# A change to a kernel

A Trainium2 kernel in raw Bass. Each change is traced through the code before it is run; then its result is given, and at the end why.

## The inputs

From the reference program:

~~~python
kernel_name = 'mk_xattn_seq_d1_seqx_r8_0a319d'
_drawn_inputs = setup_inputs
def setup_inputs(seed: int=0):
    np.random.seed(seed)
    _w = jnp.asarray
    def _rec_inputs():
        import jax
        import jax.numpy as jnp
        _rk = jax.random.key(seed)
        x = -0.0002928 + 1 * jax.random.normal(jax.random.fold_in(_rk, 1), (128, 64, 128), jnp.float32)
        _lenS = 64 - jax.random.randint(jax.random.fold_in(_rk, 7), (128,), 0, max(1, 64 // 4) + 1, jnp.int32)
        _lenS2 = 64 - jax.random.randint(jax.random.fold_in(_rk, 8), (128,), 0, max(1, 64 // 4) + 1, jnp.int32)
        _ctx_1024P = jax.random.normal(jax.random.fold_in(_rk, 11), (128, 16, 128), jnp.float32)
        _ctx_1024c = jax.random.dirichlet(jax.random.fold_in(_rk, 511), 0.3 * jnp.ones((16,), jnp.float32), (128, 64))
        _ctx_1024t = jnp.einsum('bsk,bkd->bsd', _ctx_1024c, _ctx_1024P)
        _ctx_1024t = _ctx_1024t * jax.lax.rsqrt(jnp.mean(jnp.square(_ctx_1024t)) + 1e-12) * 0.953939
        ctx_1024 = -1.39393e-06 + 0.999914 * (_ctx_1024t + 0.3 * jax.random.normal(jax.random.fold_in(_rk, 611), (128, 64, 128), jnp.float32))
        return (x, ctx_1024)
    x, ctx_1024 = _rec_inputs()
    def _L0_xattn_setup():
        import jax, jax.numpy as jnp
        import numpy as np
        DIM = 128
        HEADS = 16
        HEAD_DIM = DIM // HEADS
        SCALE = HEAD_DIM ** (-0.5)
        EPS = 1e-05
        key = jax.random.key(seed)
        ks = jax.random.split(key, 12)
        b, n, d = (2, 256, DIM)
        s = d ** (-0.5)
        return {'x': jax.random.normal(ks[0], (b, n, d), jnp.float32), 'context': jax.random.normal(ks[1], (b, n, d), jnp.float32), 'Wq': jax.random.normal(ks[2], (d, d), jnp.float32) * s, 'bq': jnp.zeros((d,), jnp.float32), 'Wk': jax.random.normal(ks[3], (d, d), jnp.float32) * s, 'bk': jnp.zeros((d,), jnp.float32), 'Wv': jax.random.normal(ks[4], (d, d), jnp.float32) * s, 'bv': jnp.zeros((d,), jnp.float32), 'Wo': jax.random.normal(ks[5], (d, d), jnp.float32) * s, 'bo': jnp.zeros((d,), jnp.float32), 'gamma': jnp.ones((d,), jnp.float32), 'beta': jnp.zeros((d,), jnp.float32)}
    _L0_xattn_all = _L0_xattn_setup()
    _L0_xattn_in = {k: v for k, v in _L0_xattn_all.items() if k in ('Wq', 'bq', 'Wk', 'bk', 'Wv', 'bv', 'Wo', 'bo', 'gamma', 'beta')}
    del _L0_xattn_all
    return {'x': x, 'ctx_1024': ctx_1024, 'L0_xattn_Wq': _L0_xattn_in['Wq'], 'L0_xattn_bq': _L0_xattn_in['bq'], 'L0_xattn_Wk': _L0_xattn_in['Wk'], 'L0_xattn_bk': _L0_xattn_in['bk'], 'L0_xattn_Wv': _L0_xattn_in['Wv'], 'L0_xattn_bv': _L0_xattn_in['bv'], 'L0_xattn_Wo': _L0_xattn_in['Wo'], 'L0_xattn_bo': _L0_xattn_in['bo'], 'L0_xattn_gamma': _L0_xattn_in['gamma'], 'L0_xattn_beta': _L0_xattn_in['beta']}
def setup_inputs(seed=0):
    import zlib
    import numpy as np
    out = dict(_drawn_inputs(seed))
    spreads = {'L0_xattn_bq': (0.0, 0.327),
     'L0_xattn_bk': (0.0, 0.8),
     'L0_xattn_bv': (0.0, 0.1),
     'L0_xattn_bo': (0.0, 0.1),
     'L0_xattn_gamma': (1.0, 0.2),
     'L0_xattn_beta': (0.0, 0.1)}
    factors = {}
    for name, (base, spread) in spreads.items():
        noise = np.random.default_rng([zlib.crc32(name.encode()), seed]).standard_normal(out[name].shape)
        drawn = base * np.exp(spread * noise) if base else spread * noise
        out[name] = jnp.asarray(drawn.astype(out[name].dtype))
    for name, factor in factors.items():
        out[name] = (out[name] * factor).astype(out[name].dtype)
    return out
~~~

## The kernel

This version passes the check below. Lines that stand in the diff are not repeated here, as marked.

~~~python
from contextlib import ExitStack
import concourse.bass as bass
from concourse import mybir
F32 = mybir.dt.float32
BF16 = mybir.dt.bfloat16
ALU = mybir.AluOpType
ACT = mybir.ActivationFunctionType
AX_X = mybir.AxisListType.X
P = 128
BATCHES = 128
SEQ = 64
HEADS = 16
HD = P // HEADS
PAIRS = HEADS // 2
EPS = 1e-5
SCALE = HD ** -0.5
CB = 8
T = CB * SEQ
CHUNKS = BATCHES // CB
TILES = T // P
RING = 3
# ... lines 22 to 29 stand in the diff
HALF = PAIRS // 2
class Chunk:
    def __init__(self, turn, base):
        self.turn, self.base = turn, base
        self.ring = base % RING
    def next(self, n):
        return Chunk(self.turn, self.base + n)
    def exists(self):
        return not isinstance(self.turn, int) or 0 <= self.base < CHUNKS
    def has(self, back):
        return self.next(-back).exists()
    def times(self, per, plus=0):
        return self.turn * (per * RING) + (per * self.base + plus)
    def ring_times(self, per, plus=0):
        return self.turn * per + (per * (self.base // RING) + plus)
def if_exists(c, do, *args):
# ... lines 46 to 59 stand in the diff
    x_v = x.rearrange("(c t p) d -> p c t d", p=P, t=TILES)
    out_v = out.rearrange("(c t p) d -> p c t d", p=P, t=TILES)
    with ExitStack() as ctx:
        def sb(name, shape, dt=F32):
            return ctx.enter_context(nc.sbuf_tensor(name, shape, dt))
        def bank(name, dt=F32):
            return ctx.enter_context(nc.psum_tensor(name, [P, 512 if dt == F32 else 1024], dt))
        def sem(name):
            return ctx.enter_context(nc.semaphore(name))
        wq_s, wk_s, wv_s, wo_s = (sb(n, [P, P]) for n in ("wq_s", "wk_s", "wv_s", "wo_s"))
        bqk_s = sb("bqk_s", [P, 2])
        bv_s = sb("bv_s", [P, P])
        bo_s = sb("bo_s", [P, P])
        gamma_s = sb("gamma_s", [P, P])
        beta_s = sb("beta_s", [P, P])
        ident_s = sb("ident_s", [P, P], BF16)
        den_mask_s = sb("den_mask_s", [P, 2, 32])
# ... lines 77 to 93 stand in the diff
        minus_half, quarter = sb("minus_half", [P, TILES]), sb("quarter", [P, TILES])
        mean_sum = sb("mean_sum", [P, TILES])
        mean_diff = sb("mean_diff", [P, TILES])
        dev_sum = sb("dev_sum", [P, TILES])
        diff_sq = sb("diff_sq", [P, TILES])
        neg_mean = sb("neg_mean", [P, TILES])
        scaled_dev = sb("scaled_dev", [P, TILES])
        var4 = sb("var4", [P, TILES])
        var_eps = sb("var_eps", [P, TILES])
        rstd = sb("rstd", [P, TILES])
        shift = sb("shift", [P, TILES])
        row_banks = [bank(f"row_bank{i}") for i in range(2)]
        key_banks = [bank(f"key_bank{i}") for i in range(2)]
        pv_bank = bank("pv_bank")
        den_bank = bank("den_bank")
# ... lines 109 to 115 stand in the diff
        v_zeroed = sem("v_zeroed")
        half_set = sem("half_set")
        bias_product = sem("bias_product")
        bias_ready = sem("bias_ready")
        xT_loaded = [sem(f"xT_loaded{r}") for r in range(RING)]
        cT_loaded = [sem(f"cT_loaded{r}") for r in range(RING)]
        x_loaded = [sem(f"x_loaded{r}") for r in range(RING)]
        projected = [sem("q_projected"), sem("k_projected")]
        v_projected = sem("v_projected")
        hi_ready = [sem("q_hi_ready"), sem("k_hi_ready")]
        rest_ready = [sem("q_rest_ready"), sem("k_rest_ready")]
        mid_ready = [sem("q_mid_ready"), sem("k_mid_ready")]
        lo_ready = [sem("q_lo_ready"), sem("k_lo_ready")]
        parts_written = [sem("q_parts_written"), sem("k_parts_written")]
        stack_loaded = [sem(f"stack_loaded{r}") for r in range(RING)]
        v_placed = sem("v_placed")
        rows_scored = sem("rows_scored")
        rows_maxed = sem("rows_maxed")
        max_step = sem("max_step")
        max_split = sem("max_split")
        max_turned = sem("max_turned")
        maxT_ready = sem("maxT_ready")
        maxT_written = sem("maxT_written")
        max_loaded = [sem(f"max_loaded{r}") for r in range(RING)]
# ... lines 140 to 145 stand in the diff
        out_projected = sem("out_projected")
        x_biased = sem("x_biased")
        y_ready = sem("y_ready")
        moments_ready = sem("moments_ready")
        norm_step = sem("norm_step")
        norm_ready = sem("norm_ready")
        normed = sem("normed")
        scaled = sem("scaled")
        out_ready = sem("out_ready")
        stored = [sem(f"stored{r}") for r in range(RING)]
        const_loads = [(wq_s, wq), (wk_s, wk), (bqk_s, bqk), (wv_s, wv), (ident_s, ident),
                       (wo_s, wo), (bv_s, bv_cols), (bo_s, bo), (gamma_s, gamma), (beta_s, beta)]
        CONSTS = 16 * (len(const_loads) + 1)
        block = ctx.enter_context(nc.Block())
        @block.sync
        def _(sp):
            def load_turned(c):
                if c.has(RING):
# ... lines 164 to 174 stand in the diff
                    sp.wait_ge(ready[i], c.times(1, 1))
                    at = t if i == 0 else PARTS - 1 - t
                    sp.dma_start(part_dram[c.ring, i, at].rearrange("d e hp x -> (e hp) d x"),
                                 parts[i][t][:, :]).then_inc(parts_written[i], 16)
            def load_stack(c, i):
# ... lines 180 to 209 stand in the diff
                sp.dma_start(dst[:], src[:]).then_inc(consts_loaded, 16)
            sp.dma_start(den_mask_s[:, :, :], den_mask[:]).then_inc(consts_loaded, 16)
            for r in range(RING):
                sp.wait_ge(stack_zeroed, r + 1)
# ... lines 214 to 232 stand in the diff
        @block.tensor
        def _(pe):
# ... lines 235 to 257 stand in the diff
                if u == 0:
                    pe.wait_ge(stack_loaded[c.ring], c.ring_times(STACK_LOADS, STACK_LOADS))
                if u >= 2 or c.has(1):
                    pe.wait_ge(rows_maxed, c.times(UNITS, u - 1))
                for b in range(2):
                    for j in range(HALF):
                        hp, batch = half * HALF + j, 2 * b2 + b
                        mm = pe.matmul(row_banks[u % 2][b * SEQ:(b + 1) * SEQ, j * 2 * SEQ:(j + 1) * 2 * SEQ],
                                       q_stack[c.ring][0:STACK, hp, batch * SEQ:(batch + 1) * SEQ],
                                       k_stack[c.ring][0:STACK, hp, batch, :, :].rearrange("r e s -> r (e s)"),
                                       start=True, stop=True)
                mm.then_inc(rows_scored, 1)
            def turn_max(c):
                if c.next(1).exists():
                    pe.wait_ge(v_placed, c.next(1).times(4, 4))
                pe.wait_ge(max_split, c.times(1, 1))
                for g in range(2):
                    src = max_parts[:, 2 * g:2 * g + 2, :, :, :].rearrange("p b hp e t -> p (b hp e t)")
                    dst = misc1[0:2 * PAIRS * MAX_ROWS, g * 64:(g + 1) * 64].bitcast(BF16)
                    mm = pe.transpose(dst, src, ident_s[:, :])
# ... lines 278 to 284 stand in the diff
                    pe.wait_ge(exp_done, c.times(CB, b - 1))
                for hp in range(PAIRS):
                    mm = pe.matmul(key_banks[b % 2][:, hp * SEQ:(hp + 1) * SEQ],
                                   k_stack[c.ring][0:FULL, hp, b, :, :].rearrange("r e s -> r (e s)"),
                                   q_stack[c.ring][0:FULL, hp, b * SEQ:(b + 1) * SEQ],
                                   start=True, stop=True)
                mm.then_inc(keys_scored, 1)
            def weigh_v(c, b):
# ... lines 293 to 309 stand in the diff
                                       probs[:, 2 * g + odd, :, :].rearrange("p b s -> p (b s)"),
                                       start=(odd == 0), stop=(odd == 1))
# ... lines 312 to 318 stand in the diff
                                   start=True, stop=True)
                mm.then_inc(out_projected, 1)
            pe.wait_ge(consts_loaded, CONSTS)
            pe.matmul(den_bank[:, 0:P], bv_s[:, :], wo_s[:, :], start=True, stop=True).then_inc(bias_product, 1)
            pe.wait_ge(bias_ready, 1)
# ... lines 324 to 357 stand in the diff
        def _(act):
            def take_hi(c, i):
                act.wait_ge(projected[i], c.times(1, 1))
                if c.has(1):
                    act.wait_ge(parts_written[i], c.times(16 * PARTS))
                act.activation(parts[i][0][:, :], (misc0, misc1)[i][:, :], ACT.Identity,
                               bias=bqk_s[:, i:i + 1], scale=1.0).then_inc(hi_ready[i], 1)
# ... lines 365 to 384 stand in the diff
                    if c.has(1):
                        act.wait_ge(den_done, c.times(1))
                act.activation(probs[:, :, b, :], key_banks[b % 2][:, :].rearrange("p (hp s) -> p hp s", s=SEQ),
                               ACT.Exp, scale=SCALE).then_inc(exp_done, 1)
# ... lines 389 to 423 stand in the diff
            def take_rest(c, i):
                dve.wait_ge(hi_ready[i], c.times(1, 1))
                if c.has(1):
                    dve.wait_ge(lo_ready[i], c.times(1))
                dve.scalar_tensor_tensor(out=rest[i][:, :], in0=(misc0, misc1)[i][:, :],
                                         scalar=bqk_s[:, i:i + 1], in1=parts[i][0][:, :],
                                         op0=ALU.add, op1=ALU.subtract).then_inc(rest_ready[i], 1)
            def invert_sums(c, half):
                dve.wait_ge(den_done, c.times(1, 1))
                if c.has(1):
                    dve.wait_ge(attn_ready, c.times(1))
                at = slice(half * T // 2, (half + 1) * T // 2)
# ... lines 436 to 452 stand in the diff
                hi, mid, lo = (max_parts[:, :, :, :, t] for t in range(PARTS))
                dve.wait_ge(rows_maxed, c.times(UNITS, UNITS))
                if c.has(1):
                    dve.wait_ge(max_turned, c.times(1))
                dve.tensor_copy(hi, neg_max[:, :, :, :]).then_inc(max_step, 1)
                dve.wait_ge(max_step, c.times(3, 1))
                dve.tensor_tensor(max_rest[:, :, :, :], neg_max[:, :, :, :], hi, ALU.subtract).then_inc(max_step, 1)
                dve.wait_ge(max_step, c.times(3, 2))
                dve.tensor_copy(mid, max_rest[:, :, :, :]).then_inc(max_step, 1)
                dve.wait_ge(max_step, c.times(3, 3))
                dve.tensor_tensor(lo, max_rest[:, :, :, :], mid, ALU.subtract).then_inc(max_split, 1)
            def add_residual(c):
                dve.wait_ge(out_projected, c.times(1, 1))
                dve.wait_ge(x_biased, c.times(1, 1))
                x_now = x_s[:, c.ring, :, :].rearrange("p t d -> p (t d)")
                dve.tensor_tensor(x_now, misc0[:, :], x_now, ALU.add).then_inc(y_ready, 1)
            def moments(c):
                dve.wait_ge(y_ready, c.times(1, 1))
                if c.has(1):
                    dve.wait_ge(norm_ready, c.times(1))
                for t in range(TILES):
                    i = dve.bn_stats(stats[:, t, :], x_s[:, c.ring, t, :])
                i.then_inc(moments_ready, 1)
            dve.memset(k_stack[0][:, :, :, :, :], 0.0).then_inc(stack_zeroed, 1)
            dve.wait_ge(bias_product, 1)
# ... lines 478 to 491 stand in the diff
        @block.gpsimd
        def _(pool):
            def take_lo(c, i):
                pool.wait_ge(mid_ready[i], c.times(1, 1))
                if c.has(1):
                    pool.wait_ge(parts_written[i], c.times(16 * PARTS))
                pool.tensor_tensor(parts[i][2][:, :], rest[i][:, :], parts[i][1][:, :],
                                   ALU.subtract).then_inc(lo_ready[i], 1)
            def add_bias(c):
                pool.wait_ge(x_loaded[c.ring], c.ring_times(16, 16))
                x_now = x_s[:, c.ring, :, :]
                pool.tensor_tensor(x_now, x_now, bo_s[:, :].unsqueeze(1).broadcast_to([P, TILES, P]),
                                   ALU.add).then_inc(x_biased, 1)
            def norm_factors(c):
                steps = 7
                mean0, dev0, mean1, dev1 = (stats[:, :, k] for k in (1, 2, 4, 5))
                pool.wait_ge(moments_ready, c.times(1, 1))
                pool.tensor_tensor(mean_sum[:, :], mean0, mean1, ALU.add).then_inc(norm_step, 1)
                pool.tensor_tensor(mean_diff[:, :], mean0, mean1, ALU.subtract).then_inc(norm_step, 1)
                pool.tensor_tensor(dev_sum[:, :], dev0, dev1, ALU.add).then_inc(norm_step, 1)
                pool.wait_ge(norm_step, c.times(steps, 3))
                pool.tensor_tensor(diff_sq[:, :], mean_diff[:, :], mean_diff[:, :], ALU.mult)
                pool.tensor_scalar(neg_mean[:, :], mean_sum[:, :], -0.5, None, ALU.mult)
                pool.tensor_scalar(scaled_dev[:, :], dev_sum[:, :], 4.0 / P, 4 * EPS, ALU.mult,
                                   ALU.add).then_inc(norm_step, 1)
                pool.wait_ge(norm_step, c.times(steps, 4))
                pool.tensor_tensor(var4[:, :], scaled_dev[:, :], diff_sq[:, :], ALU.add).then_inc(norm_step, 1)
                pool.wait_ge(norm_step, c.times(steps, 5))
                pool.tensor_tensor(var_eps[:, :], var4[:, :], quarter[:, :], ALU.mult).then_inc(norm_step, 1)
                pool.wait_ge(norm_step, c.times(steps, 6))
                if c.has(1):
                    pool.wait_ge(normed, c.times(1))
                pool.tensor_tensor(rstd[:, :], var_eps[:, :], minus_half[:, :], ALU.pow).then_inc(norm_step, 1)
# ... lines 525 to 531 stand in the diff
                pool.wait_ge(scaled, c.times(1, 1))
                pool.tensor_tensor(o_now, o_now, beta_s[:, :].unsqueeze(1).broadcast_to([P, TILES, P]),
                                   ALU.add).then_inc(out_ready, 1)
            for r in range(1, RING):
                pool.wait_ge(stack_zeroed, r)
                pool.memset(k_stack[r][:, :, :, :, :], 0.0).then_inc(stack_zeroed, 1)
            for r in range(RING):
                pool.memset(v_cols[r][:, :, :, :], 0.0).then_inc(v_zeroed, 1)
            pool.memset(minus_half[:, :], -0.5).then_inc(half_set, 1)
            pool.memset(quarter[:, :], 0.25).then_inc(half_set, 1)
            pool.wait_ge(half_set, 2)
# ... lines 543 to 556 stand in the diff
    import numpy as np
    from concourse import bacc
    from concourse.bass_utils import run_bass_kernel_spmd
    def rows(a):
        return np.ascontiguousarray(np.asarray(a).reshape(BATCHES * SEQ, P))
    def turned(a):
        return np.ascontiguousarray(rows(a).T)
    def by_member(a):
        a = np.asarray(a)
        return np.ascontiguousarray(np.moveaxis(a.reshape(*a.shape[:-1], PAIRS, 2, HD), -2, -3).reshape(a.shape))
    def in_all_rows(a):
        return np.ascontiguousarray(np.broadcast_to(np.asarray(a)[None, :], (P, P)))
    bf16 = ml_dtypes.bfloat16
    den_mask = np.zeros((2, SEQ, 2, 2, 2, HD), np.float32)
    max_ones = np.zeros((2, PARTS, PAIRS, CB, 2, SEQ), bf16)
    for e in range(2):
        for odd in range(2):
            den_mask[e, :, odd, odd, e, :] = 1
        max_ones[e, :, :, :, e, :] = 1
    arrays = {
        "xT": turned(x), "cT": turned(ctx_1024), "x": rows(x),
        "wq": by_member(L0_xattn_Wq), "wk": by_member(L0_xattn_Wk),
        "wv": np.asarray(L0_xattn_Wv), "wo": np.asarray(L0_xattn_Wo),
        "bqk": np.ascontiguousarray(np.stack([by_member(L0_xattn_bq), by_member(L0_xattn_bk)], 1)),
        "bo": in_all_rows(L0_xattn_bo), "bv_cols": np.ascontiguousarray(in_all_rows(L0_xattn_bv).T),
        "gamma": in_all_rows(L0_xattn_gamma), "beta": in_all_rows(L0_xattn_beta),
        "ident": np.eye(P, dtype=bf16), "den_mask": den_mask.reshape(P, 2, 32),
        "max_ones": max_ones.reshape(MAX_ROWS, PAIRS * CB * 2 * SEQ),
    }
    nc = bacc.Bacc("TRN2", target_bir_lowering=False, num_devices=1)
    args = [nc.dram_tensor(f"{n}_dram", a.shape, mybir.dt.from_np(a.dtype), kind="ExternalInput").ap()
            for n, a in arrays.items()]
    out = nc.dram_tensor("out_dram", [BATCHES * SEQ, P], F32, kind="ExternalOutput").ap()
    xattn_program(nc, *args, out)
    r = run_bass_kernel_spmd(nc, [{f"{n}_dram": a for n, a in arrays.items()}], core_ids=[0])
    return r.results[0]["out_dram"].reshape(BATCHES, SEQ, P)
~~~

## The check

Each version is built for the chip and then run in the instruction-level simulator with its race detector on. The run must end, and the outputs must be finite and agree with the reference within bounds. A version can fail by a data race, a semaphore race, a deadlock, NaN or inf, wrong values, a read of memory that it has not written, or a refusal by the build. The simulator fills memory that was never written with NaN and refuses most reads of bytes that still belong to an earlier tile. The race detector takes semaphore waits and drains, with what follows from them, as order. Queue order serves between TensorE's matmuls and transposes, except in the row-tile case below; on another engine it does not order a compute instruction's write after an earlier compute instruction's read, whatever the distance. It also counts as data races, when nothing orders them, two engines on one PSUM bank and 32-partition quadrant, reads included; two matmuls from different row tiles of one tiling mode into one bank and quadrant; and two Pool instructions in which different Q7 cores both read or both write the same 16 partitions, the cores being counted from each operand's start partition. A wait on an engine's compute instruction covers its earlier compute instructions. Most reads of SBUF or PSUM bytes last written under another tensor's name are refused, padding included.

## Change 1, to the kernel above

~~~diff
--- before.py
+++ after.py
@@ -22,8 +22,8 @@
 PARTS = 3
 RUNS = [(0, 3), (3, 2), (5, 1)]
 PRODUCTS = 6
-MEMBER_ROWS = PRODUCTS * HD
-STACK = 2 * MEMBER_ROWS
+PART_ROWS = HD * 2
+STACK = PRODUCTS * PART_ROWS
 MAX_ROWS = 2 * PARTS
 FULL = STACK + MAX_ROWS
 UNITS = CB
@@ -46,14 +46,14 @@
     if c.exists():
         do(c, *args)
 def slots(eng, slot):
-    first = RING + 1
+    first = RING
     full = (CHUNKS - RING - first) // RING
     for n in range(-2, first):
         slot(Chunk(0, n))
     with eng.Fori(0, full) as turn:
         for r in range(RING):
             slot(Chunk(turn, first + r))
-    for n in range(first + full * RING, CHUNKS + 1):
+    for n in range(first + full * RING, CHUNKS + 2):
         slot(Chunk(0, n))
 def xattn_program(nc, xT, cT, x, wq, wk, wv, wo, bqk, bo, bv_cols, gamma, beta, ident, den_mask,
                   max_ones, out):
@@ -77,17 +77,17 @@
         xT_s = sb("xT_s", [P, RING, T])
         cT_s = sb("cT_s", [P, RING, T])
         x_s = sb("x_s", [P, RING, TILES, P])
-        o_s = sb("o_s", [P, RING, TILES, P])
         parts = [[sb(f"part{i}{t}", [P, T], BF16) for t in range(PARTS)] for i in range(2)]
         rest = [sb(f"rest{i}", [P, T]) for i in range(2)]
         q_stack = [sb(f"q_stack{r}", [P, PAIRS, T], BF16) for r in range(RING)]
         k_stack = [sb(f"k_stack{r}", [P, PAIRS, CB, 2, SEQ], BF16) for r in range(RING)]
-        v_cols = [sb(f"v_cols{r}", [P, CB, PAIRS, 32]) for r in range(RING)]
+        v_cols = [sb(f"v_cols{r}", [P, 2, CB // 2, PAIRS, 32]) for r in range(RING)]
         probs = sb("probs", [P, PAIRS, CB, SEQ])
         neg_max = sb("neg_max", [P, CB // 2, PAIRS, 2])
         max_rest = sb("max_rest", [P, CB // 2, PAIRS, 2])
         max_parts = sb("max_parts", [P, CB // 2, PAIRS, 2, PARTS], BF16)
         maxT = sb("maxT", [P, 2, P], BF16)
+        pv_s = sb("pv_s", [P, T])
         recip = sb("recip", [P, T])
         attnT = sb("attnT", [P, T])
         stats = sb("stats", [P, TILES, 6])
@@ -109,7 +109,7 @@
         misc0 = bank("misc0")
         misc1 = bank("misc1")
         part_dram = nc.dram_tensor("part_dram", [RING, 2, PARTS, HD, 2, PAIRS, T], BF16, kind="Internal").ap()
-        max_dram = nc.dram_tensor("max_dram", [PAIRS, MAX_ROWS, CB // 2, P], BF16, kind="Internal").ap()
+        max_dram = nc.dram_tensor("max_dram", [2, PAIRS * MAX_ROWS, 2 * P], BF16, kind="Internal").ap()
         consts_loaded = sem("consts_loaded")
         ones_loaded = sem("ones_loaded")
         stack_zeroed = sem("stack_zeroed")
@@ -140,6 +140,7 @@
         keys_scored = sem("keys_scored")
         exp_done = sem("exp_done")
         pv_done = sem("pv_done")
+        pv_copied = sem("pv_copied")
         den_done = sem("den_done")
         recip_done = sem("recip_done")
         attn_ready = sem("attn_ready")
@@ -164,11 +165,11 @@
                     sp.wait_ge(projected[0], c.times(1, 1 - RING))
                 sp.dma_start(xT_s[:, c.ring, :], xT[:, bass.ds(c.times(T), T)]).then_inc(xT_loaded[c.ring], 16)
                 if c.has(RING):
-                    sp.wait_ge(v_projected, c.times(2, 2 * (1 - RING)))
+                    sp.wait_ge(v_projected, c.times(1, 1 - RING))
                 sp.dma_start(cT_s[:, c.ring, :], cT[:, bass.ds(c.times(T), T)]).then_inc(cT_loaded[c.ring], 16)
             def load_x(c):
                 if c.has(RING):
-                    sp.wait_ge(normed, c.times(1, 1 - RING))
+                    sp.wait_ge(stored[c.ring], c.ring_times(16))
                 sp.dma_start(x_s[:, c.ring, :, :], x_v[:, c.times(1), :, :]).then_inc(x_loaded[c.ring], 16)
             def write_parts(c, i):
                 for t, ready in enumerate((hi_ready, mid_ready, lo_ready)):
@@ -180,30 +181,28 @@
                 sp.wait_ge(parts_written[i], c.times(16 * PARTS, 16 * PARTS))
                 if not isinstance(c.turn, int) or c.base < RING:
                     sp.wait_ge(stack_zeroed, RING)
-                rows_dram = part_dram[c.ring, i].rearrange("t d e hp x -> e (t d) (hp x)")
-                for e in range(2):
-                    for first, n in RUNS:
-                        row = e * MEMBER_ROWS + first * HD
-                        at = 0 if i == 0 else (PARTS - n) * HD
-                        src = rows_dram[e, at:at + n * HD, :]
-                        if i == 0:
-                            dst = q_stack[c.ring][row:row + n * HD, :, :].rearrange("r hp x -> r (hp x)")
-                        else:
-                            dst = k_stack[c.ring][row:row + n * HD, :, :, e, :].rearrange("r hp b s -> r (hp b) s")
-                            src = src.rearrange("r (hb s) -> r hb s", s=SEQ)
-                        sp.dma_start(dst, src).then_inc(stack_loaded[c.ring], 16)
+                rows_dram = part_dram[c.ring, i].rearrange("t d e hp x -> (t d e) (hp x)")
+                for first, n in RUNS:
+                    row, end = first * PART_ROWS, (first + n) * PART_ROWS
+                    if i == 0:
+                        sp.dma_start(q_stack[c.ring][row:end, :, :].rearrange("r hp x -> r (hp x)"),
+                                     rows_dram[0:n * PART_ROWS, :]).then_inc(stack_loaded[c.ring], 16)
+                        continue
+                    for e in range(2):
+                        src = rows_dram[(PARTS - n) * PART_ROWS + e:PARTS * PART_ROWS:2, :]
+                        sp.dma_start(k_stack[c.ring][row + e:end:2, :, :, e, :].rearrange("r hp b s -> r (hp b) s"),
+                                     src.rearrange("r (hb s) -> r hb s", s=SEQ)).then_inc(stack_loaded[c.ring], 16)
             def move_max(c):
                 sp.wait_ge(maxT_ready, c.times(1, 1))
-                rows = max_dram.rearrange("hp r b x -> (hp r) b x")
-                for b in range(CB // 2):
-                    p0 = (b % 2) * PAIRS * MAX_ROWS
-                    sp.dma_start(rows[:, b, :], maxT[p0:p0 + PAIRS * MAX_ROWS, b // 2, :]).then_inc(maxT_written, 16)
-                sp.wait_ge(maxT_written, c.times(16 * CB // 2, 16 * CB // 2))
-                sp.dma_start(q_stack[c.ring][STACK:FULL, :, :],
-                             max_dram.rearrange("hp r b x -> r hp (b x)")).then_inc(max_loaded[c.ring], 16)
+                sp.dma_start(max_dram.rearrange("w r x -> (w r) x"),
+                             maxT[0:2 * PAIRS * MAX_ROWS, :, :].rearrange("r g x -> r (g x)")).then_inc(maxT_written, 16)
+                sp.wait_ge(maxT_written, c.times(16, 16))
+                for w in range(2):
+                    sp.dma_start(q_stack[c.ring][STACK:FULL, :, w * T // 2:(w + 1) * T // 2],
+                                 max_dram[w].rearrange("(hp r) x -> r hp x", r=MAX_ROWS)).then_inc(max_loaded[c.ring], 16)
             def store(c):
                 sp.wait_ge(out_ready, c.times(1, 1))
-                sp.dma_start(out_v[:, c.times(1), :, :], o_s[:, c.ring, :, :]).then_inc(stored[c.ring], 16)
+                sp.dma_start(out_v[:, c.times(1), :, :], x_s[:, c.ring, :, :]).then_inc(stored[c.ring], 16)
             sp.dma_start(*[a[:] for a in const_loads[0]]).then_inc(consts_loaded, 16)
             load_turned(Chunk(0, 0))
             for dst, src in const_loads[1:]:
@@ -214,19 +213,15 @@
                 sp.dma_start(k_stack[r][STACK:FULL, :, :, :, :].rearrange("r hp b e s -> r (hp b e s)"),
                              max_ones[:]).then_inc(ones_loaded, 16)
             def slot(n):
-                for c, do in ((n.next(3), load_turned), (n.next(1), load_x)):
-                    if c.exists():
-                        do(c)
-                c = n.next(2)
-                if c.exists():
-                    write_parts(c, 0)
-                    write_parts(c, 1)
-                    load_stack(c, 0)
-                    load_stack(c, 1)
-                if n.next(1).exists():
-                    move_max(n.next(1))
-                if n.next(-1).exists():
-                    store(n.next(-1))
+                p, m, g = n.next(2), n.next(1), n.next(-2)
+                if_exists(n.next(3), load_turned)
+                if_exists(p, write_parts, 0)
+                if_exists(p, write_parts, 1)
+                if_exists(p, load_stack, 0)
+                if_exists(p, load_stack, 1)
+                if_exists(n, load_x)
+                if_exists(m, move_max)
+                if_exists(g, store)
             slots(sp, slot)
             for r in range(RING):
                 sp.wait_ge(stored[r], 16 * len(range(r, CHUNKS, RING)))
@@ -235,23 +230,23 @@
             def project(c, i):
                 src, w, loaded = ((xT_s, wq_s, xT_loaded), (cT_s, wk_s, cT_loaded))[i]
                 pe.wait_ge(loaded[c.ring], c.ring_times(16, 16))
-                if not c.has((4, 2)[i]):
-                    if c.has(1):
-                        pe.wait_ge(v_placed, c.times(4, (-2, 0)[i]))
-                elif i == 0:
+                if i == 0 and c.has(4):
                     pe.wait_ge(y_ready, c.times(1, -3))
-                else:
+                elif i == 0 and c.has(1):
+                    pe.wait_ge(hi_ready[0], c.times(1))
+                    pe.wait_ge(rest_ready[0], c.times(1))
+                elif i == 1 and c.has(2):
                     pe.wait_ge(maxT_ready, c.times(1, -1))
+                elif i == 1 and c.has(1):
+                    pe.wait_ge(v_placed, c.times(4))
                 pe.matmul((misc0, misc1)[i][:, :], w[:, :], src[:, c.ring, :], start=True,
                           stop=True).then_inc(projected[i], 1)
-            def project_v(c, half):
-                pe.wait_ge(hi_ready[half], c.times(1, 1))
-                pe.wait_ge(rest_ready[half], c.times(1, 1))
-                for j in range(CB // 2):
-                    rows = cT_s[:, c.ring, :].rearrange("p (b s) -> p b s", s=SEQ)[:, half * CB // 2 + j, :]
-                    for e in range(2):
-                        mm = pe.matmul((misc0, misc1)[half][e * SEQ:(e + 1) * SEQ, j * P:(j + 1) * P],
-                                       rows, wv_s[:, :], start=True, stop=True)
+            def project_v(c):
+                pe.wait_ge(hi_ready[1], c.times(1, 1))
+                pe.wait_ge(rest_ready[1], c.times(1, 1))
+                for t in range(TILES):
+                    mm = pe.matmul(misc1[:, t * P:(t + 1) * P], cT_s[:, c.ring, t * P:(t + 1) * P], wv_s[:, :],
+                                   start=True, stop=True)
                 mm.then_inc(v_projected, 1)
             def score_rows(c, u):
                 b2, half = u // 2, u % 2
@@ -278,7 +273,7 @@
                 mm.then_inc(max_turned, 1)
             def score_keys(c, b):
                 if b == 0:
-                    pe.wait_ge(max_loaded[c.ring], c.ring_times(16, 16))
+                    pe.wait_ge(max_loaded[c.ring], c.ring_times(32, 32))
                     if not isinstance(c.turn, int) or c.base < RING:
                         pe.wait_ge(ones_loaded, 16 * RING)
                 if b >= 2 or c.has(1):
@@ -293,17 +288,19 @@
                 if b == 0:
                     pe.wait_ge(v_placed, c.times(4, 4))
                     if c.has(1):
-                        pe.wait_ge(attn_ready, c.times(1))
+                        pe.wait_ge(pv_copied, c.times(1))
                 pe.wait_ge(exp_done, c.times(CB, b + 1))
                 for odd in range(2):
                     for g in range(PAIRS // 2):
                         hp = 2 * g + odd
                         mm = pe.matmul(pv_bank[32 * g:32 * g + 32, b * SEQ:(b + 1) * SEQ],
-                                       v_cols[c.ring][:, b, hp, :], probs[:, hp, b, :],
+                                       v_cols[c.ring][:, b % 2, b // 2, hp, :], probs[:, hp, b, :],
                                        start=(odd == 0), stop=(odd == 1))
                 if b == CB - 1:
                     mm.then_inc(pv_done, 1)
             def sum_keys(c):
+                if c.has(1):
+                    pe.wait_ge(recip_done, c.times(2))
                 for odd in range(2):
                     for g in range(PAIRS // 2):
                         mm = pe.matmul(den_bank[32 * g:32 * g + 32, :], den_mask_s[:, odd, :],
@@ -312,7 +309,8 @@
                 mm.then_inc(den_done, 1)
             def project_out(c):
                 if c.next(3).exists():
-                    pe.wait_ge(v_placed, c.next(3).times(4, 2))
+                    pe.wait_ge(hi_ready[0], c.next(3).times(1, 1))
+                    pe.wait_ge(rest_ready[0], c.next(3).times(1, 1))
                 pe.wait_ge(attn_ready, c.times(1, 1))
                 for t in range(TILES):
                     mm = pe.matmul(misc0[:, t * P:(t + 1) * P], attnT[:, t * P:(t + 1) * P], wo_s[:, :],
@@ -324,34 +322,26 @@
             def slot(n):
                 p, m, a, f = n.next(2), n.next(1), n, n.next(-1)
                 if_exists(p, project, 0)
+                if_exists(m, score_rows, 0)
                 if_exists(p, project, 1)
-                if_exists(m, score_rows, 0)
                 if_exists(m, score_rows, 1)
                 if_exists(a, score_keys, 0)
-                if_exists(p, project_v, 0)
                 if_exists(m, score_rows, 2)
                 if_exists(a, score_keys, 1)
                 if_exists(a, weigh_v, 0)
-                if_exists(p, project_v, 1)
                 if_exists(m, score_rows, 3)
-                if_exists(m, score_rows, 4)
-                if_exists(a, score_keys, 2)
-                if_exists(a, weigh_v, 1)
-                if_exists(m, score_rows, 5)
-                if_exists(a, score_keys, 3)
-                if_exists(a, weigh_v, 2)
-                if_exists(m, score_rows, 6)
-                if_exists(m, score_rows, 7)
-                if_exists(a, score_keys, 4)
-                if_exists(a, weigh_v, 3)
-                if_exists(f, project_out)
-                if_exists(a, score_keys, 5)
-                if_exists(a, weigh_v, 4)
-                if_exists(m, turn_max)
-                for b in (6, 7):
+                if_exists(p, project_v)
+                for b in range(2, 6):
                     if_exists(a, score_keys, b)
                     if_exists(a, weigh_v, b - 1)
+                    if_exists(m, score_rows, b + 2)
+                if_exists(a, score_keys, 6)
+                if_exists(a, weigh_v, 5)
+                if_exists(a, score_keys, 7)
+                if_exists(a, weigh_v, 6)
+                if_exists(m, turn_max)
                 if_exists(a, weigh_v, 7)
+                if_exists(f, project_out)
                 if_exists(a, sum_keys)
             slots(pe, slot)
         @block.scalar
@@ -365,20 +355,25 @@
             def take_mid(c, i):
                 act.wait_ge(rest_ready[i], c.times(1, 1))
                 act.activation(parts[i][1][:, :], rest[i][:, :], ACT.Copy).then_inc(mid_ready[i], 1)
-            def place_v(c, half):
-                act.wait_ge(v_projected, c.times(2, half + 1))
+            def place_v(c):
+                act.wait_ge(v_projected, c.times(1, 1))
                 if c.has(RING):
                     act.wait_ge(pv_done, c.times(1, 1 - RING))
                 if not isinstance(c.turn, int) or c.base < RING:
                     act.wait_ge(v_zeroed, RING)
-                v = v_cols[c.ring]
-                for e in range(2):
-                    src = (misc0, misc1)[half][e * SEQ:(e + 1) * SEQ, :].rearrange(
-                        "p (bg odd e d) -> p bg odd e d", odd=2, e=2, d=HD)[:, :, :, e, :]
-                    row = CB * PAIRS * 32
-                    dst = bass.AP(v, e * SEQ * row + half * row // 2 + e * HD,
-                                  [[row, SEQ], [64, CB * PAIRS // 4], [32 + 16, 2], [1, HD]])
-                    act.activation(dst, src, ACT.Copy).then_inc(v_placed, 1)
+                row = CB * PAIRS * 32
+                for odd_batch in range(2):
+                    for e in range(2):
+                        src = misc1[odd_batch * SEQ:(odd_batch + 1) * SEQ, :].rearrange(
+                            "p (bg odd e d) -> p bg odd e d", odd=2, e=2, d=HD)[:, :, :, e, :]
+                        dst = bass.AP(v_cols[c.ring], e * SEQ * row + odd_batch * row // 2 + e * HD,
+                                      [[row, SEQ], [64, CB * PAIRS // 4], [32 + 16, 2], [1, HD]])
+                        act.activation(dst, src, ACT.Copy).then_inc(v_placed, 1)
+            def copy_pv(c):
+                act.wait_ge(pv_done, c.times(1, 1))
+                if c.has(1):
+                    act.wait_ge(attn_ready, c.times(1))
+                act.activation(pv_s[:, :], pv_bank[:, :], ACT.Copy).then_inc(pv_copied, 1)
             def exponentiate(c, b):
                 act.wait_ge(keys_scored, c.times(CB, b + 1))
                 if b == 0:
@@ -389,35 +384,33 @@
             def copy_max(c):
                 act.wait_ge(max_turned, c.times(1, 1))
                 if c.has(1):
-                    act.wait_ge(maxT_written, c.times(16 * CB // 2))
+                    act.wait_ge(maxT_written, c.times(16))
                 n = 2 * PAIRS * MAX_ROWS
                 act.activation(maxT[0:n, :, :].rearrange("p g x -> p (g x)"), misc1[0:n, 0:P].bitcast(BF16),
                                ACT.Copy).then_inc(maxT_ready, 1)
             def norm(c):
                 act.wait_ge(norm_ready, c.times(1, 1))
-                if c.has(RING):
-                    act.wait_ge(stored[c.ring], c.ring_times(16))
                 for t in range(TILES):
-                    i = act.activation(o_s[:, c.ring, t, :], x_s[:, c.ring, t, :], ACT.Identity,
+                    i = act.activation(x_s[:, c.ring, t, :], x_s[:, c.ring, t, :], ACT.Identity,
                                        bias=shift[:, t:t + 1], scale=rstd[:, t:t + 1])
                 i.then_inc(normed, 1)
             act.wait_ge(consts_loaded, CONSTS)
             def slot(n):
-                p, m, a, f = n.next(2), n.next(1), n, n.next(-1)
+                p, m, a, f, g = n.next(2), n.next(1), n, n.next(-1), n.next(-2)
+                if_exists(f, copy_pv)
                 if_exists(p, take_hi, 0)
                 if_exists(p, take_hi, 1)
+                if_exists(a, exponentiate, 0)
                 if_exists(p, take_mid, 0)
                 if_exists(p, take_mid, 1)
-                if_exists(a, exponentiate, 0)
-                if_exists(p, place_v, 0)
                 if_exists(a, exponentiate, 1)
-                if_exists(p, place_v, 1)
+                if_exists(p, place_v)
                 for b in range(2, 6):
                     if_exists(a, exponentiate, b)
-                if_exists(m, copy_max)
+                if_exists(g, norm)
                 if_exists(a, exponentiate, 6)
                 if_exists(a, exponentiate, 7)
-                if_exists(f, norm)
+                if_exists(m, copy_max)
             slots(act, slot)
         @block.vector
         def _(dve):
@@ -436,17 +429,18 @@
                 dve.reciprocal(recip[:, at], den_bank[:, at]).then_inc(recip_done, 1)
             def divide(c):
                 dve.wait_ge(recip_done, c.times(2, 2))
-                dve.wait_ge(pv_done, c.times(1, 1))
+                dve.wait_ge(pv_copied, c.times(1, 1))
                 if c.has(1):
                     dve.wait_ge(out_projected, c.times(1))
-                dve.tensor_tensor(attnT[:, :], pv_bank[:, :], recip[:, :], ALU.mult).then_inc(attn_ready, 1)
+                dve.tensor_tensor(attnT[:, :], pv_s[:, :], recip[:, :], ALU.mult).then_inc(attn_ready, 1)
             def max_rows(c, u):
                 dve.wait_ge(rows_scored, c.times(UNITS, u + 1))
                 if u == 0:
                     if c.has(1):
                         dve.wait_ge(max_split, c.times(1))
-                b2, half = u // 2, u % 2
-                dve.tensor_reduce(neg_max[:, b2, half * HALF:(half + 1) * HALF, :].rearrange("p hp e -> p (hp e)"),
+                pair, half = u // 2, u % 2
+                place = 2 * (pair % 2) + pair // 2
+                dve.tensor_reduce(neg_max[:, place, half * HALF:(half + 1) * HALF, :].rearrange("p hp e -> p (hp e)"),
                                   row_banks[u % 2][:, :].rearrange("p (h s) -> p h s", s=SEQ), AX_X, ALU.max,
                                   negate=True).then_inc(rows_maxed, 1)
             def split_max(c):
@@ -478,14 +472,15 @@
             dve.tensor_tensor(bo_s[:, :], den_bank[:, 0:P], bo_s[:, :], ALU.add).then_inc(bias_ready, 1)
             def slot(n):
                 p, m, f = n.next(2), n.next(1), n.next(-1)
+                for u in range(2):
+                    if_exists(m, max_rows, u)
+                    if_exists(p, take_rest, u)
+                for u in range(2, UNITS):
+                    if_exists(m, max_rows, u)
+                if_exists(m, split_max)
                 if_exists(f, invert_sums, 0)
-                if_exists(p, take_rest, 0)
-                if_exists(p, take_rest, 1)
                 if_exists(f, invert_sums, 1)
                 if_exists(f, divide)
-                for u in range(UNITS):
-                    if_exists(m, max_rows, u)
-                if_exists(m, split_max)
                 if_exists(f, add_residual)
                 if_exists(f, moments)
             slots(dve, slot)
@@ -525,7 +520,7 @@
                 pool.wait_ge(norm_step, c.times(steps, 7))
                 pool.tensor_tensor(shift[:, :], neg_mean[:, :], rstd[:, :], ALU.mult).then_inc(norm_ready, 1)
             def scale_shift(c):
-                o_now = o_s[:, c.ring, :, :]
+                o_now = x_s[:, c.ring, :, :]
                 pool.wait_ge(normed, c.times(1, 1))
                 pool.tensor_tensor(o_now, o_now, gamma_s[:, :].unsqueeze(1).broadcast_to([P, TILES, P]),
                                    ALU.mult).then_inc(scaled, 1)
@@ -543,14 +538,14 @@
             pool.wait_ge(bias_ready, 1)
             pool.wait_ge(consts_loaded, CONSTS)
             def slot(n):
-                p, f = n.next(2), n.next(-1)
+                p, f, g = n.next(2), n.next(-1), n.next(-2)
+                if_exists(g, norm_factors)
                 if_exists(p, take_lo, 0)
                 if_exists(p, take_lo, 1)
                 if_exists(f, add_bias)
-                if_exists(f, norm_factors)
-                if_exists(f, scale_shift)
+                if_exists(g, scale_shift)
             slots(pool, slot)
-STACK_LOADS = 16 * 2 * 2 * len(RUNS)
+STACK_LOADS = 16 * 3 * len(RUNS)
 def kernel(x, ctx_1024, L0_xattn_Wq, L0_xattn_bq, L0_xattn_Wk, L0_xattn_bk, L0_xattn_Wv, L0_xattn_bv,
            L0_xattn_Wo, L0_xattn_bo, L0_xattn_gamma, L0_xattn_beta):
     import ml_dtypes
~~~

### Trace

1. The diff in order.
- Constants: PART_ROWS=16, STACK=6*16=96 (before 2*48=96).
- `slots`: first=3, tail to CHUNKS+1.
- Buffers: `o_s` gone, `pv_s` added, `v_cols` now five-dimensional, `max_dram` reshaped, semaphore `pv_copied` added.
- SP: the cT wait, the `load_x` wait on `stored`, interleaved stack rows, `move_max` in one write and two loads, `store` from `x_s`, slot order.
- PE: waits in `project`, one `project_v` into misc1, `max_loaded` 32, `weigh_v` on `pv_copied`, `sum_keys` on `recip_done`, `project_out` waits, slot order.
- ACT: `place_v`, `copy_pv`, in-place `norm`. DVE: `divide` from `pv_s`, `place` in `max_rows`, order. Pool: norm work moves to n-2. STACK_LOADS=144.

2. Loop bounds. full=(16-3-3)//3=3. Head slots are -2..2, the loop runs 3..11, the tail 12..17. In the loop the largest chunk is n+3=14 and the smallest n-2=1, so the symbolic `exists()` is truthful. `has(RING)` is asked only on n, n+2 and n+3, bases 3 or more, so no count goes negative. Chunk 15 is finalised as g at slot 17. Bounds agree.

3. Stack layout. Do q and k rows pair up? `(t d e)` gives q row 16t+2d+e. For k, source rows start at (3-n)*16+e with step 2 and land at row+e with step 2, which is again 16t+2d+e, in columns of e only. For run (0,3), e=1: destination 1:48:2 has 24 rows, source 1:48:2 has 24. Run (5,1): 80+e:96:2, 8 rows, source 32+e:48:2, 8 rows. With k parts reversed by `PARTS - 1 - t`, the six products are hi·lo, mid·mid, lo·hi, hi·mid, mid·hi, hi·hi. The other columns keep the memset zero. The partition stride sits in dim 0 of a DMA, and the Trainium skill's DMA page asks that partitions come from dim 0. DMAs per chunk: 3 for q plus 6 for k, 9*16=144, equal to STACK_LOADS.

4. Row maxima. place=2*(pair%2)+pair//2: pairs 0,1,2,3 go to 0,2,1,3. `turn_max` group g holds places 2g and 2g+1, so w=pair//2 selects the 48-row block and g=pair%2 the column block. `max_dram[w]` has columns g*128+x, loaded at w*256, so T offset is (2w+g)*128: pair restored. Row within a block is hp*6+e*3+t, matching max_ones (e, t). Counts: `maxT_written` 16 per chunk, `max_loaded` 32 per ring use, both waits agree. May the next write of `max_dram` overtake the loads? `move_max(c+1)` waits maxT_ready, hence turn_max(c+1) in slot c, which follows score_keys(c,0) and its wait on `max_loaded`. Ordered.

5. V placement. misc1 row odd_batch*64+s, column t*128+hp*16+e*8+d. The destination offset is e*64 rows + odd_batch*1024 + 64*bg + 48*odd + e*8, which is slot t*8+hp of 32 floats, at 16*odd+8*e. `weigh_v` reads `[b % 2, b // 2, hp]`, the same place. Source and destination start partitions may differ (64 against 0): both are 32-aligned, and the Trainium skill's VectorE model tracks input and output quadrants separately; for ScalarE it does not say such a move is refused. The earlier code kept them equal, so this is the least familiar operand; codegen gives each operand its own start address. Unwritten columns hold the memset zero, under the same tensor. The four-index memset on five dimensions relies on partial indexing, which `dst[:]` already uses on two-dimensional tensors.

6. misc1. Sequence per slot: project k(n+2), project_v(n+2), turn_max(n+1). project_v waits hi_ready[1] and rest_ready[1]. turn_max waits v_placed 4*(n+2)+4. project k(c) waits `maxT_ready` c-1, meaning copy_max(c-2), the last reader. Chunk 1 waits v_placed 4. At slot 14 turn_max(15) lacks the v wait: does copy_max(14) finish first? score_keys(14,0), earlier on PE, waited max_loaded(14), which follows maxT_ready 15. Closed.

7. misc0. project q(n+2) in slot n follows project_out(n-2) of slot n-1; `y_ready` c-3 = n-1 covers add_residual(n-2). Chunks 1..3 wait the hi and rest readers. project_out(n-1) waits hi and rest of n+2. For chunk 13 no such wait exists: attn_ready 14 comes from divide(13), after add_residual(12) on DVE. A wait on an engine's compute instruction covers its earlier compute instructions, so it is ordered.

8. pv and den. copy_pv(c) waits pv_done c+1 and attn_ready c, so divide(c-1) has read `pv_s`. weigh_v(c,0) waits pv_copied c. sum_keys(c) waits recip_done 2c, both halves of c-1. Divide waits pv_copied c+1, so `pv_s` is written before it is read. At c=0 the bias use of den_bank is closed by `bias_ready`.

9. `x_s` in place: x_loaded, then x_biased, y_ready, moments_ready, norm_ready, normed, scaled, out_ready, stored; each writer waits its predecessor. load_x(3) waits stored[0] 16, store(0) issued in slot 2. load_x(6) waits 32. The removed `stored` wait in norm guarded `o_s`, which is gone.

10. cT reuse. load_turned(3) waits v_projected 1; project_v(0) follows project k(0), so both readers are done.

11. Deadlock, middle slot n=6. PE starts with project q(8), needing y_ready(4): DVE end of slot 5, after project_out(4), PE end of slot 5. ACT's copy_pv(5) needs attn_ready of 4, DVE slot 5. exp(6,0) needs max_loaded(6), issued by SP in slot 5 after copy_max(6), ACT end of slot 5. SP's slot 5 ends with store(3): pool scale_shift(3) in slot 5, needing normed(3), ACT slot 5 before exp 6. Pool slot 6 opens with norm_factors(4), needing moments(4), DVE slot 5; take_lo(8) follows, so SP's write_parts(8) advances. DVE's split_max(7) precedes invert_sums(5) and divide(5); PE runs turn_max(7) before project_out(5), which needs divide(5), then sum_keys(6). moments(5) needs norm_ready(4), pool slot 6. Every dependency points back.

12. Order inside PE and DVE. max_rows 0, take_rest 0, max_rows 1, take_rest 1 match project 0, rows 0, project 1, rows 1. score_rows units 4..7 come at b=2..5. project_v, after rows 3, needs take_rest(p,1), which needs only max_rows up to 1. No cycle.

13. Stack reuse. load_stack(n+2) waits parts written from projected(n+2), issued after score_keys(n-1) on PE, so ring reuse is ordered. The space shrinks by 4 KiB a partition (6 KiB out, 2 KiB in).

14. Forecast: no fault stands. The riskiest new access is `norm` in place on `x_s` with the later DMA reload, closed by `sp.wait_ge(stored[c.ring], c.ring_times(16))`; the remaining doubt is builder acceptance of the step-2 partition DMA and of the 64-to-0 ScalarE move.

Verdict before the run: it passes the check (chance of passing: 85 in 100).

### Result

The version passed the check.

## Why change 1 passed

A near version failed with a semaphore race:

~~~text
SemaphoreRace: PE (I-644) waits for semaphore $140 max_loaded0 >= 16, which can be met by SP (I-128) (incremented it to 16) and also by SP (I-129) (incremented it to 32): on hardware the wait may pass after either.
~~~

From that version to this one:

~~~diff
--- before.py
+++ after.py
@@ -274,5 +274,5 @@
             def score_keys(c, b):
                 if b == 0:
-                    pe.wait_ge(max_loaded[c.ring], c.ring_times(16, 16))
+                    pe.wait_ge(max_loaded[c.ring], c.ring_times(32, 32))
                     if not isinstance(c.turn, int) or c.base < RING:
                         pe.wait_ge(ones_loaded, 16 * RING)
~~~

The change splits the load of the row maxima in two: `move_max` now runs `for w in range(2)`, and each `dma_start` into `q_stack[c.ring][STACK:FULL, :, w * T // 2:(w + 1) * T // 2]` increments `max_loaded[c.ring]` by 16. One ring use therefore adds 32. The consumer, `score_keys`, reads rows 0:FULL of the whole stack, so it needs both halves. `pe.wait_ge(max_loaded[c.ring], c.ring_times(32, 32))` asks for the full count: 32 on a ring's first use, 64 on its second.

The near version differs only in that wait, which kept `c.ring_times(16, 16)`. The message names the consequence: PE I-644 waits for `max_loaded0 >= 16`, which SP I-128 meets (to 16) and SP I-129 also (to 32). I-128 and I-129 are likely the w=0 and w=1 loads of the first chunk on ring 0. Nothing orders the two loads' completions.

The deciding rule comes from the message, and the Trainium skill's DMA page agrees: when two DMAs in flight share a semaphore, an intermediate value does not say which bytes have landed; only the full count does. The passing run shows the simulator accepts 32; a chip run is not run.

The trace in hindsight. Step 4 decided it: "`max_loaded` 32 per ring use, both waits agree", though it neither named the two DMAs sharing one semaphore nor asked what a smaller wait would admit.

Step 2's "asked only on n, n+2 and n+3, bases 3 or more" is true: the test of `has(RING)` stands in `load_turned` (n+3), `place_v` (n+2) and `load_x` (n), and their loop bases start at 6, 5 and 3. Step 3's run (0,3) count, 24 rows on each side, also recounts correctly.

Step 5's partial indexing and step 14's doubt about the step-2 partition DMA and the 64-to-0 ScalarE move are settled for build and simulator; the chip is not run. Step 12 leans on left-out memory set-up lines nowhere.

To carry over. When a change splits one DMA into several that increment the same semaphore, none of them ordered after another or after the wait, check that every wait on it asks for the sum of all their increments, per use and in the multiples for later uses.
